# A change to a kernel

A Trainium2 kernel in raw Bass. Each change is traced through the code before it is run; then its result is given, and at the end why.

## The kernel

This version passes the check below.

~~~python
from contextlib import ExitStack
import concourse.bass as bass
from concourse import mybir
F32 = mybir.dt.float32
F32R = mybir.dt.float32r
I32 = mybir.dt.int32
U32 = mybir.dt.uint32
ALU = mybir.AluOpType
ACT = mybir.ActivationFunctionType
def bass_dlrm_tower(nc, ids, dense, tables, small_ids, small_tables, w1_pairs, w1_dense, w2, params, out):
    P = 128
    B, D = dense.shape
    NT = len(tables)
    NL = len(small_tables)
    F = NT + NL + 1
    TILES = B // P
    SLOT = 32
    NS = P // SLOT
    NQ = P // NS
    HALF = (F - 1) // 2
    KP = w1_pairs.shape[0]
    NKP = w1_pairs.shape[1]
    H1 = w1_pairs.shape[2]
    H2 = w2.shape[2]
    J1, J2 = H1 // P, H2 // P
    GF = 4
    groups = [list(range(a, min(a + GF, NT))) for a in range(0, NT, GF)]
    NG = len(groups)
    QC = 8
    NCH = NQ // QC
    QB = 4
    KR = 125
    LK = [tbl.shape[0] // KR for tbl in small_tables]
    LKMAX = max(LK)
    RAW, OH = 3, 8
    assert all(k * KR == tbl.shape[0] for k, tbl in zip(LK, small_tables))
    def onehots_before(i):
        return sum(LK[:i])
    with ExitStack() as ctx:
        def sb(name, shape, dt=F32):
            return ctx.enter_context(nc.sbuf_tensor(name, shape, dt))
        def psum(name, shape):
            return ctx.enter_context(nc.psum_tensor(name, shape, F32))
        def sem(name):
            return ctx.enter_context(nc.semaphore(name))
        ids_sb = sb("ids_sb", [P, TILES, NT], I32)
        x_sb = sb("x_sb", [P, TILES, D])
        rows = sb("rows", [P, 2, NT, D])
        small_ids_sb = sb("small_ids_sb", [P, RAW, B], I32)
        table_sb = sb("table_sb", [P, RAW, LKMAX, D])
        table_hi = sb("table_hi", [P, 2, LKMAX, D], F32R)
        table_lo = sb("table_lo", [P, 2, LKMAX, D], F32R)
        onehot = sb("onehot", [P, OH, B], F32R)
        row_no_i = sb("row_no_i", [P, len(set(LK)), LKMAX], I32)
        row_no = sb("row_no", [P, len(set(LK)), LKMAX])
        ident = sb("ident", [P, P])
        featT = sb("featT", [P, TILES, NQ, NS, SLOT])
        xT = sb("xT", [P, TILES, P])
        gram = sb("gram", [P, 2, NQ, F])
        gramT = sb("gramT", [P, 2, F + HALF, SLOT])
        pairs = sb("pairs", [P, 2, F, HALF])
        pairsT = sb("pairsT", [P, 2, NKP, P])
        w1p_sb = sb("w1p_sb", [P, NKP, H1])
        w1d_sb = sb("w1d_sb", [P, 2, H1])
        w1x = sb("w1x", [P, H1])
        w2_sb = sb("w2_sb", [P, J1, H2])
        par_sb = sb("par_sb", [P, J1 + J2 + J2])
        h1T = sb("h1T", [P, 2, J1, P])
        h2T = sb("h2T", [P, 2, J2, P])
        y_sb = sb("y_sb", [1, P, TILES])
        tr_ps = psum("tr_ps", [P, 2, GF, P])
        gram_ps = psum("gram_ps", [P, 2, 2, 512])
        mlp_ps = psum("mlp_ps", [P, 2, 512])
        ids_in, x_in, w1p_in, w1d_in, w2_in, par_in = map(sem, (
            "ids_in", "x_in", "w1p_in", "w1d_in", "w2_in", "par_in"))
        rows_in = [[sem(f"rows_in_{t}_{g}") for g in range(NG)] for t in range(TILES)]
        ident_zero, ident_ready, pad_zero = sem("ident_zero"), sem("ident_ready"), sem("pad_zero")
        w1x_ready = sem("w1x_ready")
        table_in = [sem(f"table_in_{i}") for i in range(NL)]
        small_ids_in = [sem(f"small_ids_in_{i}") for i in range(NL)]
        iota_done, row_no_ready = sem("iota_done"), sem("row_no_ready")
        hi_ready, lo_ready, onehot_made = sem("hi_ready"), sem("lo_ready"), sem("onehot_made")
        onehot_used, lookup_stored = sem("onehot_used"), sem("lookup_stored")
        tr_done = sem("tr_done")
        dense_slot, tr_stored = sem("dense_slot"), sem("tr_stored")
        gram_done = sem("gram_done")
        diag_act, diag_dve = sem("diag_act"), sem("diag_dve")
        gramT_ready, pairs_ready = sem("gramT_ready"), sem("pairs_ready")
        pairsT_done, pairsT_ready = sem("pairsT_done"), sem("pairsT_ready")
        h1_done, h1_ready = sem("h1_done"), sem("h1_ready")
        h2_done, h2_ready = sem("h2_done"), sem("h2_ready")
        y_done, y_ready, y_out = sem("y_done"), sem("y_ready"), sem("y_out")
        LAST = TILES - 1
        def h1_block(t, j):
            if t == LAST:
                return (tr_ps[:, 0, 0, :], tr_ps[:, 1, 0, :], gram_ps[:, 0, 0, 0:P], gram_ps[:, 0, 1, 0:P])[j]
            return mlp_ps[:, j % 2, (j // 2) * P:(j // 2 + 1) * P]
        def turn(t, g):
            return 1 + t * NG + g
        block = ctx.enter_context(nc.Block())
        @block.sync
        def _(sp):
            def small_table(i):
                if i >= RAW:
                    sp.wait_ge(onehot_made, onehots_before(i - RAW + 1))
                src = small_tables[i].rearrange("(p k) d -> p k d", p=KR)
                for part in (slice(0, KR // 16 * 16), slice(KR // 16 * 16, KR)):
                    sp.dma_start(table_sb[part, i % RAW, 0:LK[i], :], src[part]).then_inc(table_in[i], 16)
                every = bass.AP(small_ids.tensor, small_ids[i:i + 1, :].offset, [[0, P], [1, B]])
                sp.dma_start(small_ids_sb[:, i % RAW, :], every).then_inc(small_ids_in[i], 16)
            sp.dma_start(ids_sb[:, :, :], ids.rearrange("(p t) f -> p t f", t=TILES)).then_inc(ids_in, 16)
            small_table(0)
            sp.dma_start(x_sb[:, :, :], dense.rearrange("(p t) d -> p t d", t=TILES)).then_inc(x_in, 16)
            for i in range(1, NL):
                small_table(i)
            sp.dma_start(par_sb[:, :], params).then_inc(par_in, 16)
            sp.dma_start(w1d_sb[:, :, :], w1_dense).then_inc(w1d_in, 16)
            sp.dma_start(w1p_sb[0:KP, :, :], w1_pairs).then_inc(w1p_in, 16)
            sp.dma_start(w2_sb[:, :, :], w2).then_inc(w2_in, 16)
            sp.wait_ge(y_ready, TILES)
            sp.dma_start(out.rearrange("(a p t) o -> a p (t o)", a=1, t=TILES), y_sb[:, :, :]).then_inc(y_out, 16)
            sp.wait_ge(y_out, 16)
        @block.gpsimd
        def _(pool):
            nc.gpsimd.memset(ident[:, :], 0.0).then_inc(ident_zero, 1)
            pool.wait_ge(ident_zero, 1)
            nc.gpsimd.affine_select(out=ident[:, :], in_=ident[:, :], compare_op=ALU.not_equal, fill=1.0,
                                    base=0, pattern=[[-1, P]], channel_multiplier=1).then_inc(ident_ready, 1)
            for m, n in enumerate(sorted(set(LK))):
                last = nc.gpsimd.iota(row_no_i[:, m, :], pattern=[[1, LKMAX]], base=0, channel_multiplier=n)
            last.then_inc(iota_done, 1)
            pool.wait_ge(ids_in, 16)
            for t in range(TILES):
                for g, fs in enumerate(groups):
                    if t >= 2:
                        pool.wait_ge(tr_done, turn(t - 2, g) + 1)
                    for f in fs:
                        pool.indirect_dma_start(
                            out=rows[:, t % 2, f, :], out_offset=None, in_=tables[f][:, :],
                            in_offset=bass.IndirectOffsetOnAxis(ap=ids_sb[:, t, f:f + 1].bitcast(U32), axis=0),
                        ).then_inc(rows_in[t][g], 16)
        def store_features(copy, t, g, n):
            fs = groups[g]
            src = tr_ps[:, n % 2, 0:len(fs), :].rearrange("d f (s q) -> d f s q", s=NS)
            dst = featT[:, t, :, :, 1 + fs[0]:2 + fs[-1]].rearrange("d q s f -> d f s q")
            return copy(dst, src)
        def store_diagonal(copy, t, c, s):
            src = gram_ps[SLOT * s:SLOT * (s + 1), (t * NCH + c) % 2, :, 0:QB * NS * F]
            src = src.rearrange("p b (q r g) -> p b q r g", q=QB, r=NS)[:, :, :, s, :]
            dst = gram[SLOT * s:SLOT * (s + 1), t % 2, c * QC:(c + 1) * QC, :]
            return copy(dst.rearrange("p (b q) g -> p b q g", q=QB), src)
        @block.scalar
        def _(act):
            def features(t, g):
                n = turn(t, g)
                act.wait_ge(tr_done, n + 1)
                store_features(nc.scalar.copy, t, g, n).then_inc(tr_stored, 1)
            def diagonals(t, c):
                act.wait_ge(gram_done, t * NCH + c + 1)
                if c == 0 and t >= 2:
                    act.wait_ge(gramT_ready, t - 1)
                for s in (0, 1):
                    last = store_diagonal(nc.scalar.copy, t, c, s)
                last.then_inc(diag_act, 1)
            def hidden1(t):
                if t >= 2:
                    act.wait_ge(h2_done, J2 * (t - 1))
                for j in range(J1):
                    act.wait_ge(h1_done, t * J1 + j + 1)
                    nc.scalar.activation(h1T[:, t % 2, j, :], h1_block(t, j), ACT.Relu,
                                         bias=par_sb[:, j:j + 1]).then_inc(h1_ready, 1)
            def hidden2(t):
                if t >= 2:
                    act.wait_ge(y_done, t - 1)
                for j in range(J2):
                    act.wait_ge(h2_done, t * J2 + j + 1)
                    nc.scalar.activation(h2T[:, t % 2, j, :], mlp_ps[:, j, 0:P], ACT.Relu,
                                         bias=par_sb[:, J1 + j:J1 + j + 1]).then_inc(h2_ready, 1)
            def result(t):
                act.wait_ge(y_done, t + 1)
                nc.scalar.copy(y_sb[0:1, :, t], mlp_ps[0:1, 0, 0:P]).then_inc(y_ready, 1)
            def high_part(i):
                act.wait_ge(table_in[i], 32)
                if i >= 2:
                    act.wait_ge(onehot_used, onehots_before(i - 1))
                nc.scalar.copy(table_hi[0:KR, i % 2, 0:LK[i], :],
                               table_sb[0:KR, i % RAW, 0:LK[i], :]).then_inc(hi_ready, 1)
            def store_lookup(i):
                act.wait_ge(onehot_used, onehots_before(i + 1))
                dst = featT[:, :, :, :, 1 + NT + i].rearrange("d t q s -> d t s q")
                src = gram_ps[:, i % 2, 0, :].rearrange("d (t s q) -> d t s q", t=TILES, s=NS)
                nc.scalar.copy(dst, src).then_inc(lookup_stored, 1)
            high_part(0)
            act.wait_ge(tr_done, 1)
            act.wait_ge(dense_slot, 1)
            nc.scalar.copy(xT[:, :, :], tr_ps[:, 0, :, :]).then_inc(tr_stored, 1)
            for i in range(NL):
                if i + 1 < NL:
                    high_part(i + 1)
                store_lookup(i)
                features(i // NG, i % NG)
            for g in range(NG):
                if turn(0, g) > NL:
                    features(0, g)
            act.wait_ge(par_in, 16)
            for t in range(TILES):
                for c in range(NCH):
                    diagonals(t, c)
                    if t >= 1:
                        if c == 1:
                            hidden1(t - 1)
                        if c == 2:
                            hidden2(t - 1)
                        if c == 3:
                            result(t - 1)
                if t + 1 < TILES:
                    for g in range(NG):
                        if turn(t + 1, g) > NL:
                            features(t + 1, g)
            hidden1(LAST)
            hidden2(LAST)
            result(LAST)
        @block.vector
        def _(dve):
            def diagonals(t, c):
                dve.wait_ge(gram_done, t * NCH + c + 1)
                for s in (2, 3):
                    last = store_diagonal(nc.vector.tensor_copy, t, c, s)
                last.then_inc(diag_dve, 1)
            def arrange_pairs(t):
                dve.wait_ge(diag_dve, NCH * (t + 1))
                dve.wait_ge(diag_act, NCH * (t + 1))
                src = gram[:, t % 2, :, :].rearrange("p q g -> p g q")
                nc.vector.transpose(gramT[:, t % 2, 0:F, :], src)
                nc.vector.transpose(gramT[:, t % 2, F:F + HALF, :], src[:, 0:HALF, :]).then_inc(gramT_ready, 1)
                dve.wait_ge(gramT_ready, t + 1)
                if t >= 2:
                    dve.wait_ge(pairsT_done, t - 1)
                flat = gramT[:, t % 2, :, :].rearrange("p g f -> p (g f)")
                diag = bass.AP(flat.tensor, flat.offset + SLOT, [list(flat.ap[0]), [SLOT + 1, F], [SLOT, HALF]])
                nc.vector.tensor_copy(pairs[:, t % 2, :, :], diag).then_inc(pairs_ready, 1)
            def pairs_turned(t):
                dve.wait_ge(pairsT_done, t + 1)
                if t >= 2:
                    dve.wait_ge(h1_done, J1 * (t - 1))
                nc.vector.tensor_copy(pairsT[0:KP, t % 2, :, :],
                                      mlp_ps[0:KP, 1, 0:NKP * P].rearrange("p (c b) -> p c b", c=NKP)
                                      ).then_inc(pairsT_ready, 1)
            def low_part(i):
                dve.wait_ge(hi_ready, i + 1)
                if i >= 2:
                    dve.wait_ge(onehot_used, onehots_before(i - 1))
                nc.vector.tensor_tensor(table_lo[0:KR, i % 2, 0:LK[i], :], table_sb[0:KR, i % RAW, 0:LK[i], :],
                                        table_hi[0:KR, i % 2, 0:LK[i], :].bitcast(F32),
                                        ALU.subtract).then_inc(lo_ready, 1)
            def onehots(i):
                dve.wait_ge(small_ids_in[i], 16)
                kind = sorted(set(LK)).index(LK[i])
                for k in range(LK[i]):
                    n = onehots_before(i) + k
                    if n >= OH:
                        dve.wait_ge(onehot_used, n - OH + 1)
                    nc.vector.tensor_scalar(onehot[0:KR, n % OH, :], small_ids_sb[0:KR, i % RAW, :],
                                            row_no[0:KR, kind, k:k + 1], None,
                                            ALU.is_equal).then_inc(onehot_made, 1)
            nc.vector.memset(featT[:, :, :, :, F:SLOT], 0.0).then_inc(pad_zero, 1)
            dve.wait_ge(iota_done, 1)
            nc.vector.tensor_copy(row_no[:, :, :], row_no_i[:, :, :]).then_inc(row_no_ready, 1)
            dve.wait_ge(row_no_ready, 1)
            dve.wait_ge(tr_done, 1)
            nc.vector.tensor_copy(featT[:, :, :, :, 0].rearrange("d t q s -> d t s q"),
                                  tr_ps[:, 0, :, :].rearrange("d t (s q) -> d t s q", s=NS)).then_inc(dense_slot, 1)
            for i in range(NL):
                low_part(i)
                onehots(i)
            dve.wait_ge(w1d_in, 16)
            nc.vector.tensor_tensor(w1x[:, :], w1d_sb[:, 0, :], w1d_sb[:, 1, :], ALU.add).then_inc(w1x_ready, 1)
            for t in range(TILES):
                for c in range(NCH):
                    diagonals(t, c)
                    if t >= 1 and c == 0:
                        pairs_turned(t - 1)
                arrange_pairs(t)
            pairs_turned(LAST)
        @block.tensor
        def _(pe):
            def turn_features(t, g):
                n = turn(t, g)
                pe.wait_ge(rows_in[t][g], 16 * len(groups[g]))
                if n >= 2:
                    pe.wait_ge(tr_stored, n - 1)
                for i, f in enumerate(groups[g]):
                    last = nc.tensor.transpose(tr_ps[:, n % 2, i, :], rows[:, t % 2, f, :], ident[:, :])
                last.then_inc(tr_done, 1)
            def gram_chunk(t, c):
                m = t * NCH + c
                if m >= 2:
                    pe.wait_ge(diag_act, m - 1)
                    pe.wait_ge(diag_dve, m - 1)
                for i in range(QC):
                    q = c * QC + i
                    four = featT[:, t, q, :, :]
                    dst = gram_ps[:, m % 2, i // QB, (i % QB) * NS * F:(i % QB + 1) * NS * F]
                    last = nc.tensor.matmul(dst.rearrange("p (s f) -> p s f", s=NS),
                                            four.rearrange("d s f -> d (s f)"), four[:, :, 0:F],
                                            start=True, stop=True)
                last.then_inc(gram_done, 1)
            def turn_pairs(t):
                pe.wait_ge(pairs_ready, t + 1)
                if t >= 1:
                    pe.wait_ge(h2_ready, J2 * t)
                flat = pairs[:, t % 2, :, :].rearrange("p f k -> p (f k)")
                for c in range(NKP):
                    last = nc.tensor.transpose(mlp_ps[0:KP, 1, c * P:(c + 1) * P], flat[:, c * KP:(c + 1) * KP],
                                               ident[:, :])
                last.then_inc(pairsT_done, 1)
            def layer1_dense(t, j):
                nc.tensor.matmul(h1_block(t, j), w1x[:, j * P:(j + 1) * P], xT[:, t, :], start=True, stop=False)
            def layer1(t):
                pe.wait_ge(pairsT_ready, t + 1)
                if 1 <= t < LAST:
                    pe.wait_ge(y_ready, t)
                for j in range(J1):
                    if t < LAST:
                        if j >= 2:
                            pe.wait_ge(h1_ready, t * J1 + j - 1)
                        layer1_dense(t, j)
                    for c in range(NKP):
                        last = nc.tensor.matmul(h1_block(t, j), w1p_sb[0:KP, c, j * P:(j + 1) * P],
                                                pairsT[0:KP, t % 2, c, :], start=False, stop=(c == NKP - 1))
                    last.then_inc(h1_done, 1)
            def layer2_product(t, j, c):
                last = nc.tensor.matmul(mlp_ps[:, j, 0:P], w2_sb[:, c, j * P:(j + 1) * P],
                                        h1T[:, t % 2, c, :], start=(c == 0), stop=(c == J1 - 1))
                if c == J1 - 1:
                    last.then_inc(h2_done, 1)
            def layer2(t):
                for j in range(J2):
                    pe.wait_ge(h1_ready, t * J1 + J1 - 1 + j)
                    for c in range(J1):
                        if j == 0 and c == J1 - 1:
                            pe.wait_ge(h1_ready, (t + 1) * J1)
                        layer2_product(t, j, c)
            def layer2_last(t):
                pe.wait_ge(y_ready, t)
                for c in range(J1):
                    pe.wait_ge(h1_ready, t * J1 + c + 1)
                    for j in range(J2):
                        layer2_product(t, j, c)
            def layer3(t):
                for c in range(J2):
                    pe.wait_ge(h2_ready, t * J2 + c + 1)
                    last = nc.tensor.matmul(mlp_ps[0:1, 0, 0:P], par_sb[:, J1 + J2 + c:J1 + J2 + c + 1],
                                            h2T[:, t % 2, c, :], start=(c == 0), stop=(c == J2 - 1))
                last.then_inc(y_done, 1)
            def lookup(i):
                if i >= 2:
                    pe.wait_ge(lookup_stored, i - 1)
                pe.wait_ge(lo_ready, i + 1)
                for k in range(LK[i]):
                    n = onehots_before(i) + k
                    pe.wait_ge(onehot_made, n + 1)
                    nc.tensor.matmul(gram_ps[:, i % 2, 0, :], table_hi[0:KR, i % 2, k, :], onehot[0:KR, n % OH, :],
                                     start=(k == 0), stop=False)
                    nc.tensor.matmul(gram_ps[:, i % 2, 0, :], table_lo[0:KR, i % 2, k, :], onehot[0:KR, n % OH, :],
                                     start=False, stop=(k == LK[i] - 1)).then_inc(onehot_used, 1)
            pe.wait_ge(ident_ready, 1)
            pe.wait_ge(x_in, 16)
            for t in range(TILES):
                last = nc.tensor.transpose(tr_ps[:, 0, t, :], x_sb[:, t, :], ident[:, :])
            last.then_inc(tr_done, 1)
            for i in range(NL):
                lookup(i)
                turn_features(i // NG, i % NG)
            for g in range(NG):
                if turn(0, g) > NL:
                    turn_features(0, g)
            pe.wait_ge(pad_zero, 1)
            pe.wait_ge(lookup_stored, NL)
            pe.wait_ge(w1x_ready, 1)
            pe.wait_ge(w1p_in, 16)
            pe.wait_ge(w2_in, 16)
            pe.wait_ge(par_in, 16)
            for t in range(TILES):
                pe.wait_ge(tr_stored, turn(t, NG - 1) + 1)
                for c in range(NCH):
                    gram_chunk(t, c)
                    if t >= 1:
                        if c == 0:
                            turn_pairs(t - 1)
                        if c == 1:
                            layer1(t - 1)
                        if c == 2:
                            layer2(t - 1)
                        if c == 3:
                            layer3(t - 1)
                if t + 1 < TILES:
                    for g in range(NG):
                        if turn(t + 1, g) > NL:
                            turn_features(t + 1, g)
            pe.wait_ge(diag_act, NCH * TILES - 1)
            pe.wait_ge(diag_dve, NCH * TILES - 1)
            for j in range(J1):
                layer1_dense(LAST, j)
            turn_pairs(LAST)
            layer1(LAST)
            layer2_last(LAST)
            layer3(LAST)
def kernel(**inputs):
    import numpy as np
    import concourse.bacc as bacc
    from concourse.bass_utils import run_bass_kernel_spmd
    P = 128
    NT = 26
    SMALL = 8
    F = NT + 1
    HALF = (F - 1) // 2
    D = inputs["r_dense_features"].shape[1]
    w1 = np.asarray(inputs["W_top1"])
    H1 = w1.shape[1]
    H2 = inputs["W_top2"].shape[1]
    by_size = sorted(range(NT), key=lambda f: inputs[f"tbl_{f}"].shape[0])
    small, large = sorted(by_size[:SMALL]), sorted(by_size[SMALL:])
    slots = [0] + [1 + f for f in large + small]
    place = np.zeros((F, F), np.int64)
    iu, ju = np.triu_indices(F, k=1)
    place[iu, ju] = place[ju, iu] = D + np.arange(len(iu))
    order = np.array([place[slots[f], slots[(f + k) % F]] for f in range(F) for k in range(1, HALF + 1)])
    KP = F * HALF // 3
    w1_pairs = w1[order].reshape(3, KP, H1).transpose(1, 0, 2)
    w1_dense = np.stack([w1[0:D], w1[D + len(iu):]], axis=1)
    w2 = np.asarray(inputs["W_top2"]).reshape(-1, P, H2).transpose(1, 0, 2)
    params = np.concatenate([np.asarray(inputs[k]).reshape(-1, P).T for k in ("b_top1", "b_top2", "W_top3")], axis=1)
    ids = np.asarray(inputs["ids"])
    B = ids.shape[0]
    small_ids = ids[:, small].reshape(P, B // P, SMALL).transpose(2, 1, 0).reshape(SMALL, B)
    data = {"ids": ids[:, large], "small_ids": small_ids, "dense": inputs["r_dense_features"], "w1_pairs": w1_pairs,
            "w1_dense": w1_dense, "w2": w2, "params": params}
    data.update({f"tbl_{i}": inputs[f"tbl_{i}"] for i in range(NT)})
    nc = bacc.Bacc("TRN2", target_bir_lowering=False, num_devices=1)
    arrays, aps = {}, {}
    for name, a in data.items():
        a = np.ascontiguousarray(a)
        arrays[f"in_{name}"] = a
        aps[name] = nc.dram_tensor(f"in_{name}", a.shape, mybir.dt.from_np(a.dtype), kind="ExternalInput").ap()
    out = nc.dram_tensor("out_y", (B, 1), F32, kind="ExternalOutput").ap()
    bass_dlrm_tower(nc, aps["ids"], aps["dense"], [aps[f"tbl_{i}"] for i in large],
                    aps["small_ids"], [aps[f"tbl_{i}"] for i in small], aps["w1_pairs"], aps["w1_dense"], aps["w2"], aps["params"], out)
    r = run_bass_kernel_spmd(nc, [arrays], core_ids=[0])
    return r.results[0]["out_y"]
~~~

## The check

Each version is built for the chip and then run in the instruction-level simulator with its race detector on. The run must end, and the outputs must be finite and agree with the reference within bounds. A version can fail by a data race, a semaphore race, a deadlock, NaN or inf, wrong values, a read of memory that it has not written, or a refusal by the build. The simulator fills memory that was never written with NaN and refuses most reads of bytes that still belong to an earlier tile. The race detector takes semaphore waits and drains, with what follows from them, as order. Queue order serves between TensorE's matmuls and transposes, except in the row-tile case below; on another engine it does not order a compute instruction's write after an earlier compute instruction's read, whatever the distance. It also counts as data races, when nothing orders them, two engines on one PSUM bank and 32-partition quadrant, reads included; two matmuls from different row tiles of one tiling mode into one bank and quadrant; and two Pool instructions in which different Q7 cores both read or both write the same 16 partitions, the cores being counted from each operand's start partition. A wait on an engine's compute instruction covers its earlier compute instructions. Most reads of SBUF or PSUM bytes last written under another tensor's name are refused, padding included.

## Change 1, to the kernel above

~~~diff
--- before.py
+++ after.py
@@ -33,6 +33,7 @@
     LK = [tbl.shape[0] // KR for tbl in small_tables]
     LKMAX = max(LK)
     RAW, OH = 3, 8
+    assert LK[0] <= OH
     assert all(k * KR == tbl.shape[0] for k, tbl in zip(LK, small_tables))
     def onehots_before(i):
         return sum(LK[:i])
@@ -82,7 +83,7 @@
         hi_ready, lo_ready, onehot_made = sem("hi_ready"), sem("lo_ready"), sem("onehot_made")
         onehot_used, lookup_stored = sem("onehot_used"), sem("lookup_stored")
         tr_done = sem("tr_done")
-        dense_slot, tr_stored = sem("dense_slot"), sem("tr_stored")
+        tr_stored = sem("tr_stored")
         gram_done = sem("gram_done")
         diag_act, diag_dve = sem("diag_act"), sem("diag_dve")
         gramT_ready, pairs_ready = sem("gramT_ready"), sem("pairs_ready")
@@ -91,6 +92,7 @@
         h2_done, h2_ready = sem("h2_done"), sem("h2_ready")
         y_done, y_ready, y_out = sem("y_done"), sem("y_ready"), sem("y_out")
         LAST = TILES - 1
+        BEFORE_PAIRS = 2
         def h1_block(t, j):
             if t == LAST:
                 return (tr_ps[:, 0, 0, :], tr_ps[:, 1, 0, :], gram_ps[:, 0, 0, 0:P], gram_ps[:, 0, 1, 0:P])[j]
@@ -102,16 +104,18 @@
         def _(sp):
             def small_table(i):
                 if i >= RAW:
+                    sp.wait_ge(lo_ready, i - RAW + 1)
                     sp.wait_ge(onehot_made, onehots_before(i - RAW + 1))
+                every = bass.AP(small_ids.tensor, small_ids[i:i + 1, :].offset, [[0, P], [1, B]])
+                sp.dma_start(small_ids_sb[:, i % RAW, :], every).then_inc(small_ids_in[i], 16)
                 src = small_tables[i].rearrange("(p k) d -> p k d", p=KR)
                 for part in (slice(0, KR // 16 * 16), slice(KR // 16 * 16, KR)):
                     sp.dma_start(table_sb[part, i % RAW, 0:LK[i], :], src[part]).then_inc(table_in[i], 16)
-                every = bass.AP(small_ids.tensor, small_ids[i:i + 1, :].offset, [[0, P], [1, B]])
-                sp.dma_start(small_ids_sb[:, i % RAW, :], every).then_inc(small_ids_in[i], 16)
             sp.dma_start(ids_sb[:, :, :], ids.rearrange("(p t) f -> p t f", t=TILES)).then_inc(ids_in, 16)
             small_table(0)
+            small_table(1)
             sp.dma_start(x_sb[:, :, :], dense.rearrange("(p t) d -> p t d", t=TILES)).then_inc(x_in, 16)
-            for i in range(1, NL):
+            for i in range(2, NL):
                 small_table(i)
             sp.dma_start(par_sb[:, :], params).then_inc(par_in, 16)
             sp.dma_start(w1d_sb[:, :, :], w1_dense).then_inc(w1d_in, 16)
@@ -191,13 +195,15 @@
                 src = gram_ps[:, i % 2, 0, :].rearrange("d (t s q) -> d t s q", t=TILES, s=NS)
                 nc.scalar.copy(dst, src).then_inc(lookup_stored, 1)
             high_part(0)
-            act.wait_ge(tr_done, 1)
-            act.wait_ge(dense_slot, 1)
-            nc.scalar.copy(xT[:, :, :], tr_ps[:, 0, :, :]).then_inc(tr_stored, 1)
             for i in range(NL):
                 if i + 1 < NL:
                     high_part(i + 1)
                 store_lookup(i)
+                if i == 0:
+                    act.wait_ge(tr_done, 1)
+                    nc.scalar.copy(featT[:, :, :, :, 0].rearrange("d t q s -> d t s q"),
+                                   tr_ps[:, 0, :, :].rearrange("d t (s q) -> d t s q", s=NS))
+                    nc.scalar.copy(xT[:, :, :], tr_ps[:, 0, :, :]).then_inc(tr_stored, 1)
                 features(i // NG, i % NG)
             for g in range(NG):
                 if turn(0, g) > NL:
@@ -206,17 +212,14 @@
             for t in range(TILES):
                 for c in range(NCH):
                     diagonals(t, c)
-                    if t >= 1:
-                        if c == 1:
-                            hidden1(t - 1)
-                        if c == 2:
-                            hidden2(t - 1)
-                        if c == 3:
-                            result(t - 1)
-                if t + 1 < TILES:
-                    for g in range(NG):
-                        if turn(t + 1, g) > NL:
-                            features(t + 1, g)
+                for g in range(NG if t < LAST else 0):
+                    if turn(t + 1, g) > NL:
+                        features(t + 1, g)
+                    if g == BEFORE_PAIRS + 1:
+                        hidden1(t)
+                if t < LAST:
+                    hidden2(t)
+                    result(t)
             hidden1(LAST)
             hidden2(LAST)
             result(LAST)
@@ -267,10 +270,9 @@
             dve.wait_ge(iota_done, 1)
             nc.vector.tensor_copy(row_no[:, :, :], row_no_i[:, :, :]).then_inc(row_no_ready, 1)
             dve.wait_ge(row_no_ready, 1)
-            dve.wait_ge(tr_done, 1)
-            nc.vector.tensor_copy(featT[:, :, :, :, 0].rearrange("d t q s -> d t s q"),
-                                  tr_ps[:, 0, :, :].rearrange("d t (s q) -> d t s q", s=NS)).then_inc(dense_slot, 1)
-            for i in range(NL):
+            onehots(0)
+            low_part(0)
+            for i in range(1, NL):
                 low_part(i)
                 onehots(i)
             dve.wait_ge(w1d_in, 16)
@@ -278,10 +280,8 @@
             for t in range(TILES):
                 for c in range(NCH):
                     diagonals(t, c)
-                    if t >= 1 and c == 0:
-                        pairs_turned(t - 1)
                 arrange_pairs(t)
-            pairs_turned(LAST)
+                pairs_turned(t)
         @block.tensor
         def _(pe):
             def turn_features(t, g):
@@ -356,21 +356,29 @@
             def lookup(i):
                 if i >= 2:
                     pe.wait_ge(lookup_stored, i - 1)
+                pe.wait_ge(hi_ready, i + 1)
+                bank = gram_ps[:, i % 2, 0, :]
+                def product(part, k, n, **group):
+                    return nc.tensor.matmul(bank, part[0:KR, i % 2, k, :], onehot[0:KR, n % OH, :], **group)
+                if i == 0:
+                    for k in range(LK[0]):
+                        pe.wait_ge(onehot_made, k + 1)
+                        product(table_hi, k, k, start=(k == 0), stop=False)
                 pe.wait_ge(lo_ready, i + 1)
                 for k in range(LK[i]):
                     n = onehots_before(i) + k
-                    pe.wait_ge(onehot_made, n + 1)
-                    nc.tensor.matmul(gram_ps[:, i % 2, 0, :], table_hi[0:KR, i % 2, k, :], onehot[0:KR, n % OH, :],
-                                     start=(k == 0), stop=False)
-                    nc.tensor.matmul(gram_ps[:, i % 2, 0, :], table_lo[0:KR, i % 2, k, :], onehot[0:KR, n % OH, :],
-                                     start=False, stop=(k == LK[i] - 1)).then_inc(onehot_used, 1)
-            pe.wait_ge(ident_ready, 1)
-            pe.wait_ge(x_in, 16)
-            for t in range(TILES):
-                last = nc.tensor.transpose(tr_ps[:, 0, t, :], x_sb[:, t, :], ident[:, :])
-            last.then_inc(tr_done, 1)
+                    if i > 0:
+                        pe.wait_ge(onehot_made, n + 1)
+                        product(table_hi, k, n, start=(k == 0), stop=False)
+                    product(table_lo, k, n, start=False, stop=(k == LK[i] - 1)).then_inc(onehot_used, 1)
             for i in range(NL):
                 lookup(i)
+                if i == 0:
+                    pe.wait_ge(ident_ready, 1)
+                    pe.wait_ge(x_in, 16)
+                    for t in range(TILES):
+                        last = nc.tensor.transpose(tr_ps[:, 0, t, :], x_sb[:, t, :], ident[:, :])
+                    last.then_inc(tr_done, 1)
                 turn_features(i // NG, i % NG)
             for g in range(NG):
                 if turn(0, g) > NL:
@@ -385,19 +393,16 @@
                 pe.wait_ge(tr_stored, turn(t, NG - 1) + 1)
                 for c in range(NCH):
                     gram_chunk(t, c)
-                    if t >= 1:
-                        if c == 0:
-                            turn_pairs(t - 1)
-                        if c == 1:
-                            layer1(t - 1)
-                        if c == 2:
-                            layer2(t - 1)
-                        if c == 3:
-                            layer3(t - 1)
-                if t + 1 < TILES:
-                    for g in range(NG):
-                        if turn(t + 1, g) > NL:
-                            turn_features(t + 1, g)
+                for g in range(NG if t < LAST else 0):
+                    if turn(t + 1, g) > NL:
+                        turn_features(t + 1, g)
+                    if g == BEFORE_PAIRS:
+                        turn_pairs(t)
+                    if g == BEFORE_PAIRS + 1:
+                        layer1(t)
+                if t < LAST:
+                    layer2(t)
+                    layer3(t)
             pe.wait_ge(diag_act, NCH * TILES - 1)
             pe.wait_ge(diag_dve, NCH * TILES - 1)
             for j in range(J1):
@@ -412,7 +417,7 @@
     from concourse.bass_utils import run_bass_kernel_spmd
     P = 128
     NT = 26
-    SMALL = 8
+    SMALL = 6
     F = NT + 1
     HALF = (F - 1) // 2
     D = inputs["r_dense_features"].shape[1]
~~~

### Trace

1. The diff, hunk by hunk.
- `assert LK[0] <= OH`: build-time test, OH = 8.
- `dense_slot` removed; `BEFORE_PAIRS = 2` added.
- `small_table`: ids DMA moved ahead of the table DMAs, new wait on `lo_ready`; table 1 moved ahead of `x_sb`.
- ACT: dense copies (featT slot 0 and xT, from `tr_ps` bank 0) moved after `store_lookup(0)`; hidden1/hidden2/result moved into the same t.
- DVE: featT slot 0 copy dropped; `onehots(0)` before `low_part(0)`; `pairs_turned(t)` directly after `arrange_pairs(t)`.
- PE: lookup(0) runs all high products, then all low ones; dense transposes moved after lookup(0); the MLP of tile t runs among the transposes of t+1.
- Host: SMALL 8 to 6.

2. Constants. The h1 blocks and `tr_ps[:, 0, t, :]` fit TILES = 4 and J1 = 4, with J2 = 2. Now NT = 20 and NL = 6, so F is still 27, HALF 13, KP 117, NG = 5 full groups of four. NS = 4, NQ = 32, NCH = 4. A gram bank holds 4*4*27 = 432 columns, within 512. `rows` grows by 2*2*128*4 = 2048 bytes, `ids_sb` by 32. LKMAX cannot grow, because the six smallest tables are among the eight. Growth is small.

3. Host layout. `slots = [0] + [1 + f for f in large + small]` puts large features at 1..20 and small ones at 21..26. The kernel writes large at `1 + fs[0]:2 + fs[-1]` and small at `1 + NT + i` = 21..26. The order agrees. `small_ids` has shape [6, B], matching NL. Slots 27..31 remain the memset's.

4. The assert. Can it fire? Table sizes are not printed. With LK[0] <= 8 the eight one-hots of table 0 fit the ring; otherwise the build stops. The printed lines do not decide it, so this remains a small residual risk.

5. Sync reloads. Is `table_sb[i % 3]` overwritten early, now that `onehots(0)` precedes `low_part(0)`? For i = 3: `sp.wait_ge(lo_ready, 1)` covers low_part(0), which waited `hi_ready` 1, hence high_part(0). The `onehot_made` wait of onehots_before(1) = LK[0] covers the reads of `small_ids_sb` slot 0. For i = 5: lo_ready 3 and every one-hot of table 2. Both buffers close, and the DMA-after-DMA order follows, since the readers waited `table_in` 32 and `small_ids_in` 16.

6. Lookup start, tried for deadlock. DVE: `onehots(0)` has n < 8, so no `onehot_used` wait; then low_part(0) waits hi_ready 1 from ACT's first work. PE: hi_ready 1, one `onehot_made` wait per k, then lo_ready 1. No cycle. DVE low_part(1) needs hi_ready 2, and ACT runs high_part(1) before `store_lookup(0)`. onehots(1) may wait for `onehot_used`, which the low products raise without needing anything of table 1. SP's small_table(3) wait stands behind the x DMA and table 2, so nothing needed earlier is held back.

7. Accumulation and slot reuse in lookup(0). The first high product has start=True, later ones accumulate, and the last low one stops. No other group touches `gram_ps[:, 0, 0, :]` meanwhile. Is one-hot slot k freed before its high product ran? `onehot_used` k+1 comes from low product k, behind all high products on TensorE, and the Trainium skill's TensorE page states that MATMULs start and complete in program order. Reuse of `table_hi[0]` by high_part(2) waits onehot_used LK[0]; those low products also waited lo_ready 1, so DVE's read of `table_hi[0]` is covered.

8. Dense block. PE writes `tr_ps` bank 0 after lookup(0) and raises tr_done to 1. turn_features(0,0) has n = 1 and writes bank 1. n = 2 returns to bank 0 and waits `tr_stored` 1, raised by the xT copy. Is the featT copy before it covered, having no increment? Both are ACT instructions, and a wait on the later covers the earlier. ScalarE reading PSUM and writing SBUF is legal, and the slot-0 pattern is that of `store_lookup`. DVE no longer reads this bank, which also removes the need for `dense_slot`. Readers: gram_chunk(0,0) waits tr_stored 6, layer1_dense comes later still.

9. Transpose ring with NL = 6. The opening loop runs turns 1..5 and turn(1,0) = 6, on PE and ACT alike. In t = 0, g = 0 is skipped (6 > 6 is false) and g = 1..4 give turns 7..10. Turn n waits tr_stored n-1, meaning turn n-2 has been stored: turn 8 waits 7, turn 10 waits 9. At t = 3 the wait is turn(3,4)+1 = 21, equal to the dense block plus 20 turns. Pool reloads of `rows` wait `turn(t - 2, g) + 1`; t = 2, g = 0 waits tr_done 2, that is turn 1. The counts close.

10. The new main order, t = 0. PE: turns 7, 8, turn_pairs(0), turn 9, layer1(0), turn 10, layer2(0), layer3(0). ACT: features 7, 8, 9, hidden1(0), feature 10, hidden2(0), result(0). Does PE stall in layer1 on an ACT that is stuck? j = 2 wants h1_ready 1; ACT needs turn 9, issued before layer1, and h1_done 1. Turn 10 wants tr_stored 9, given by feature 8. DVE runs diagonals, arrange_pairs(0), then waits pairsT_done 1; PE reaches it with pairs_ready 1, ACT stores and Pool's gathers for t = 1. No cycle. PE's t = 1 chunks need diag counts 3, already given, and later ones follow as ACT finishes result(0) and DVE finishes pairs_turned(0).

11. The `mlp_ps` banks. turn_pairs(1) writes bank 1 after h2_ready 2, so ACT's reads of bank 1 are over. layer1's j = 1 enters bank 1 after `pairsT_ready`, so DVE has left. Bank 0 at t = 1 waits y_ready 1. layer1 j = 2 waits block 0's read and j = 3 block 1's. layer2 j = 0 needs h1_ready 3, ending ACT's bank 0 reads; j = 1 needs 4. layer3 writes bank 0 after h2_ready 1. No two engines meet there.

12. Last tile. `range(NG if t < LAST else 0)` is empty at t = 3 on both engines, and the tails run there. `gram_ps[:, 0]` last held m = 14; the waits for 15 on both diag semaphores free it. `tr_ps` was freed by 21. layer2_last waits y_ready 3, and turn_pairs(3) waited h2_ready 6. Output waits y_ready 4.

13. SBUF write-after-read on DVE, where queue order does not serve. `gramT[0]` is rewritten at t = 2 after the copy at t = 0 read it. pairs_turned(0) has waited pairsT_done 1, and turn_pairs(0) waited pairs_ready 1, raised by that very copy. `pairs` waits pairsT_done t-1, `pairsT` waits h1_done 4(t-1). DVE's `gram` writes follow its own `gramT_ready` wait; ACT's wait gramT_ready t-1. `h1T` and `h2T` wait h2_done and y_done.

14. Weighing. No order is missing and no cycle appeared. The riskiest new access is the reload of `table_sb` now that one-hots precede the low part; `sp.wait_ge(lo_ready, i - RAW + 1)` closes it. What remains is the unseen LK[0]. The forecast is a pass.

Verdict before the run: it passes the check (chance of passing: 90 in 100).

### Result

The version passed the check.

## Why change 1 passed

A near version failed with a data race:

~~~text
RaceCondition: Single-core race (core 0)
WRITE(table_sb) without proper synchronization with prior op READ(table_sb) which is DVE instruction #11, but this WRITE is only synchronized with DVE instructions through #10. The current op is SDMA packets on HWDGE queue of SP (qSPDynamicHW) engines 0,1,2,3,4,5,6,7,8,9,10,11,12,13,14,15 (#12 on engine 0).
Prior Instruction I-541 : DVE TensorTensor wait:S[hi_ready]>=1 out=[dt.float32r@table_lo_set:[[2048, 125], [1, 1024]]] in=[dt.float32@table_sb_set:[[3072, 125], [1, 1024]], dt.float32@table_hi_set:[[2048, 125], [1, 1024]]] op=AluOpType.subtract  update:S[lo_ready]++1
[cut]
~~~

From that version to this one:

~~~diff
--- before.py
+++ after.py
@@ -105,4 +105,5 @@
             def small_table(i):
                 if i >= RAW:
+                    sp.wait_ge(lo_ready, i - RAW + 1)
                     sp.wait_ge(onehot_made, onehots_before(i - RAW + 1))
                 every = bass.AP(small_ids.tensor, small_ids[i:i + 1, :].offset, [[0, P], [1, B]])
~~~

The weakest place is the reload of `table_sb` slot 0 by `small_table(3)`. In the earlier kernel DVE ran `low_part(0)` before `onehots(0)`, so the wait on `onehot_made` also covered the subtraction: by the check's rule, a wait on an engine's compute instruction covers its earlier compute instructions. The change puts `onehots(0)` first, and that cover goes for table 0. The new `sp.wait_ge(lo_ready, i - RAW + 1)` restores it: at i = 3 it asks for `lo_ready` 1.

The near version lacks just that line, and its message names the pair. The read is DVE #11, the `TensorTensor` that waits `hi_ready` 1 and raises `lo_ready`; the write is an SP DMA into `table_sb`, synchronized only through DVE #10. The count fits: memset is #1, the `row_no` copy #2, table 0's eight one-hots #3 to #10, `low_part(0)` #11. Eight follows from the 1024 elements read per partition over D = 128.

Later tables keep `low_part(i)` before `onehots(i)`, so `onehot_made` alone would cover the DVE reads at i = 4 and 5. `high_part(0)` is covered through `hi_ready`, which the subtraction awaits.

On a chip. No chip run of this version is shown, and a pass in the simulator leaves that open.

The trace in hindsight. Step 5 decided it: it ties the reload at i = 3 to `lo_ready` 1, and step 14 names that access as the riskiest and that line as its protection, which the near version's message confirms. Step 4 rested on table sizes that are not printed. The message settles it: table 0 has eight rows per partition, so `assert LK[0] <= OH` holds exactly, and step 6's "may wait for `onehot_used`" becomes a certain wait from the first one-hot of table 1. The pass shows the build and the check found no fault in the reordered MLP and dense block of steps 8 to 13.

To carry over. When a change reverses two instructions on one engine, list every wait on the one that used to be later: it no longer covers the reads of the other, and a buffer reload that relied on it needs a wait that covers them.
